# Causal multi-head attention, layernorm, top-1 expert layer, layernorm

A Trainium2 kernel in Tile, and a series of changes to it. Each change is traced through the code, then its result is given.

For 8 batches of 1024 tokens, `attention` walks units of one batch, one 128-query tile and one head. TensorE makes scores, probability transposes and value sums, ScalarE does the exponentials, and VectorE does reductions and PSUM copies. `finish_batch` normalises a batch's residual rows, stores them in `x1_seg` and computes router logits; after each four batches `route` gives every token a slot, grouped by expert and padded to 128, and scatters (token, weight) records to `slots`. The last loop gathers 128 tokens per slot tile, multiplies by that tile's expert weights, normalises and scatters rows to `out`. Tiles come from tagged pools with a fixed number of slots; dependencies on tiles, and the release of a slot after its last accessor, order the engines and the DMAs.

## The reference

~~~python
import numpy as np
import jax
import jax.numpy as jnp
def _softmax(x, axis=-1):
    return jax.nn.softmax(x, axis=axis)
def _gelu(x):
    return jax.nn.gelu(x, approximate=True)
def _silu(x):
    return jax.nn.silu(x)
def _sigmoid(x):
    return jax.nn.sigmoid(x)
def _layernorm(x, axis=-1, eps=1e-05):
    m = jnp.mean(x, axis=axis, keepdims=True)
    v = jnp.var(x, axis=axis, keepdims=True)
    return (x - m) / jnp.sqrt(v + eps)
def _scatter_add(tgt, idx, src, axis=0):
    return tgt.at[idx].add(src)
def _segment_sum(src, seg, n):
    return jax.ops.segment_sum(src, seg, n)
kernel_name = 'mk_seq_postln_d1_jaxref_r2_72dee5'
def setup_inputs(seed: int=0):
    np.random.seed(seed)
    _w = jnp.asarray
    def _L0_attn_setup():
        import jax, jax.numpy as jnp
        import numpy as np
        D_MODEL = 512
        NUM_HEADS = 16
        B, S = (1, 2048)
        key = jax.random.key(seed)
        kx, kq, kk, kv, ko = jax.random.split(key, 5)
        std = (1.0 / D_MODEL) ** 0.5
        def trunc(k):
            return std * jax.random.truncated_normal(k, -3.0, 3.0, (D_MODEL, D_MODEL), dtype=jnp.float32)
        return {'x': jax.random.normal(kx, (B, S, D_MODEL), dtype=jnp.float32), 'W_Q': trunc(kq), 'W_K': trunc(kk), 'W_V': trunc(kv), 'W_O': trunc(ko)}
    _L0_attn_in = _L0_attn_setup()
    def _L0_ffn_setup():
        import jax, jax.numpy as jnp
        import numpy as np
        B, S, D, E = (2, 1024, 512, 8)
        key = jax.random.key(seed)
        ks = jax.random.split(key, 5)
        x = jax.random.normal(ks[0], (B, S, D), dtype=jnp.float32)
        router_w = jax.random.normal(ks[1], (E, D), dtype=jnp.float32) * 0.02
        router_b = jnp.zeros((E,), dtype=jnp.float32)
        expert_w = jax.random.normal(ks[2], (E, D, D), dtype=jnp.float32) * 0.02
        expert_b = jnp.zeros((E, D), dtype=jnp.float32)
        return {'x': x, 'router_w': router_w, 'router_b': router_b, 'expert_w': expert_w, 'expert_b': expert_b}
    _L0_ffn_in = _L0_ffn_setup()
    _d = {'L0_attn_x': _L0_attn_in['x'], 'L0_attn_W_Q': _L0_attn_in['W_Q'], 'L0_attn_W_K': _L0_attn_in['W_K'], 'L0_attn_W_V': _L0_attn_in['W_V'], 'L0_attn_W_O': _L0_attn_in['W_O'], 'L0_ffn_router_w': _L0_ffn_in['router_w'], 'L0_ffn_router_b': _L0_ffn_in['router_b'], 'L0_ffn_expert_w': _L0_ffn_in['expert_w'], 'L0_ffn_expert_b': _L0_ffn_in['expert_b']}
    _x0 = _d['L0_attn_x']
    _d['L0_attn_x'] = jax.random.normal(jax.random.fold_in(jax.random.key(seed), 1), (8, 1024, 512), dtype=_x0.dtype)
    del _x0
    return _d
def reference(L0_attn_x, L0_attn_W_Q, L0_attn_W_K, L0_attn_W_V, L0_attn_W_O, L0_ffn_router_w, L0_ffn_router_b, L0_ffn_expert_w, L0_ffn_expert_b):
    def _L0_attn_ref(x, W_Q, W_K, W_V, W_O):
        import jax, jax.numpy as jnp
        import numpy as np
        D_MODEL = 512
        NUM_HEADS = 16
        B, S = (1, 2048)
        Bx, Sx, Dm = x.shape
        H = NUM_HEADS
        d_attn = Dm // H
        Q = x @ W_Q.T
        K = x @ W_K.T
        V = x @ W_V.T
        Q = Q.reshape(Bx, Sx, H, d_attn).transpose(0, 2, 1, 3)
        K = K.reshape(Bx, Sx, H, d_attn).transpose(0, 2, 1, 3)
        V = V.reshape(Bx, Sx, H, d_attn).transpose(0, 2, 1, 3)
        scale = 1.0 / jnp.sqrt(jnp.asarray(d_attn, dtype=x.dtype))
        attn = jnp.einsum('bhqd,bhkd->bhqk', Q, K) * scale
        causal = jnp.tril(jnp.ones((Sx, Sx), dtype=bool))
        attn = jnp.where(causal, attn, jnp.asarray(-jnp.inf, dtype=attn.dtype))
        probs = jax.nn.softmax(attn, axis=-1)
        y = jnp.einsum('bhqk,bhkd->bhqd', probs, V)
        y = y.transpose(0, 2, 1, 3).reshape(Bx, Sx, Dm)
        return y @ W_O.T
    def _L0_ffn_ref(x, router_w, router_b, expert_w, expert_b):
        import jax, jax.numpy as jnp
        import numpy as np
        B, S, D, E = (2, 1024, 512, 8)
        logits = jnp.einsum('bsd,ed->bse', x, router_w) + router_b
        probs = jax.nn.softmax(logits, axis=-1)
        weights = jnp.max(probs, axis=-1)
        top1 = jnp.argmax(probs, axis=-1)
        y_all = jnp.einsum('bsd,eod->bseo', x, expert_w) + expert_b
        y = jnp.take_along_axis(y_all, top1[:, :, None, None], axis=2)[:, :, 0, :]
        out = y * weights[:, :, None]
        return out
    x = L0_attn_x
    x = _layernorm(x + _L0_attn_ref(x, L0_attn_W_Q, L0_attn_W_K, L0_attn_W_V, L0_attn_W_O), axis=-1)
    x = _layernorm(x + _L0_ffn_ref(x, L0_ffn_router_w, L0_ffn_router_b, L0_ffn_expert_w, L0_ffn_expert_b), axis=-1)
    return x
_drawn_inputs = setup_inputs
def setup_inputs(seed=0):
    import zlib
    import numpy as np
    out = dict(_drawn_inputs(seed))
    spreads = {'L0_ffn_router_b': (0.0, 0.1), 'L0_ffn_expert_b': (0.0, 0.347)}
    factors = {}
    for name, (base, spread) in spreads.items():
        noise = np.random.default_rng([zlib.crc32(name.encode()), seed]).standard_normal(out[name].shape)
        drawn = base * np.exp(spread * noise) if base else spread * noise
        out[name] = jnp.asarray(drawn.astype(out[name].dtype))
    for name, factor in factors.items():
        out[name] = (out[name] * factor).astype(out[name].dtype)
    return out
~~~

## The kernel

This version passes the check below.

~~~python
import math
from contextlib import ExitStack
import concourse.bass as bass
import concourse.tile as tile
from concourse import mybir
from concourse._compat import with_exitstack
from concourse.masks import make_identity
F32 = mybir.dt.float32
BF16 = mybir.dt.bfloat16
I32 = mybir.dt.int32
AF = mybir.ActivationFunctionType
ALU = mybir.AluOpType
AX = mybir.AxisListType
PSUM = bass.MemoryType.PSUM
DRAM = bass.MemoryType.DRAM
P = 128
HD = 32
NSEG = 2
EPS = 1e-5
MASKED = -1e30
ROW = 128
@with_exitstack
def attn_moe_kernel(ctx: ExitStack, tc: tile.TileContext, x, xT, wqT, wkT, wvT, woT, rwT, rb, ewT, eb, out):
    nc = tc.nc
    B, S, D = x.shape
    E = rwT.shape[1]
    NH = D // HD
    NK = D // P
    HG = P // HD
    NQT = S // P
    TT = B * NQT
    TSEG = TT // NSEG
    SEG = TSEG * P
    BSEG = B // NSEG
    NTILE = (SEG + E * (P - 1)) // P
    NTOK = B * S
    scale = 1.0 / math.sqrt(HD)
    const = ctx.enter_context(tc.tile_pool(name="const", bufs=1))
    dram = ctx.enter_context(tc.tile_pool(name="dram", bufs=1, space=DRAM))
    ps_s = ctx.enter_context(tc.tile_pool(name="ps_s", bufs=2, space=PSUM))
    ps_1 = ctx.enter_context(tc.tile_pool(name="ps_1", bufs=3, space=PSUM))
    ps_v = ctx.enter_context(tc.tile_pool(name="ps_v", bufs=1, space=PSUM))
    def bank(name):
        return ps_1.tile([P, 512], F32, tag="bank", name=name)
    ident = const.tile([P, P], F32, name="ident")
    make_identity(nc, ident)
    ident_b = const.tile([P, P], BF16, name="ident_b")
    make_identity(nc, ident_b)
    cmask = const.tile([P, P], BF16, name="cmask")
    nc.gpsimd.memset(cmask, 0.0)
    nc.gpsimd.affine_select(
        out=cmask, in_=cmask, compare_op=ALU.is_ge, fill=MASKED, base=0,
        pattern=[[-1, P]], channel_multiplier=1,
    )
    before = const.tile([P, P], F32, name="before")
    nc.gpsimd.memset(before, 1.0)
    nc.gpsimd.affine_select(
        out=before, in_=before, compare_op=ALU.is_gt, fill=0.0, base=0,
        pattern=[[1, P]], channel_multiplier=-1,
    )
    ones = const.tile([P, P], F32, name="ones")
    nc.gpsimd.memset(ones, 1.0)
    eps = const.tile([P, 1], F32, name="eps")
    nc.gpsimd.memset(eps, EPS)
    rev_i = const.tile([P, E], I32, name="rev_i")
    nc.gpsimd.iota(rev_i, pattern=[[-1, E]], base=E, channel_multiplier=0)
    rev = const.tile([P, E], F32, name="rev")
    nc.vector.tensor_copy(rev, rev_i)
    first_i = const.tile([P, NTILE], I32, name="first_i")
    nc.gpsimd.iota(first_i, pattern=[[P, NTILE]], base=0, channel_multiplier=0)
    first = const.tile([P, NTILE], F32, name="first")
    nc.vector.tensor_copy(first, first_i)
    tok_i = const.tile([P, TT], I32, name="tok_i")
    nc.gpsimd.iota(tok_i, pattern=[[P, TT]], base=0, channel_multiplier=1)
    tok = const.tile([P, TT], F32, name="tok")
    nc.vector.tensor_copy(tok, tok_i)
    empty_i = const.tile([P, NTILE], I32, name="empty_i")
    nc.gpsimd.iota(empty_i, pattern=[[1, NTILE]], base=NTOK, channel_multiplier=NTILE)
    empty = const.tile([P, NTILE, 2], F32, name="empty")
    nc.gpsimd.memset(empty, 0.0)
    nc.vector.tensor_copy(empty[:, :, 0], empty_i)
    rw_sb = const.tile([P, NK, E], F32, name="rw_sb")
    nc.scalar.dma_start(out=rw_sb, in_=rwT.rearrange("(k p) e -> p k e", p=P))
    rb_sb = const.tile([P, E], F32, name="rb_sb")
    nc.scalar.dma_start(out=rb_sb, in_=rb.to_broadcast([P, E]))
    logits = const.tile([P, TT, E], F32, name="logits")
    x1_seg = [dram.tile([SEG, D], F32, name=f"x1_{s}", tag=f"x1_{s}") for s in range(NSEG)]
    slots = [dram.tile([NTILE * P, ROW], F32, name=f"slots_{s}", tag=f"slots_{s}") for s in range(NSEG)]
    records = [t.rearrange("(j p) c -> p j c", p=P)[:, :, 0:2] for t in slots]
    for s in range(NSEG):
        nc.scalar.dma_start(out=records[s], in_=empty)
    route_p = ctx.enter_context(tc.tile_pool(name="route", bufs=1))
    rec = [None] * NSEG
    gat = [None] * NSEG
    sca = [None] * NSEG
    exp_of = [None] * NSEG
    def tile3(name, shape, dt=F32):
        return route_p.tile(shape, dt, tag=name, name=name)
    def route(s):
        sh = [P, TSEG, E]
        lg = logits[:, s * TSEG : (s + 1) * TSEG, :]
        top = tile3("r_top", [P, TSEG])
        nc.vector.tensor_reduce(top, lg, AX.X, ALU.max)
        pr = tile3("r_pr", sh)
        nc.vector.tensor_tensor(pr, lg, top.unsqueeze(2).to_broadcast(sh), ALU.subtract)
        nc.scalar.activation(pr, pr, AF.Exp)
        den = tile3("r_den", [P, TSEG])
        nc.vector.tensor_reduce(den, pr, AX.X, ALU.add)
        nc.vector.reciprocal(den, den)
        nc.vector.tensor_tensor(pr, pr, den.unsqueeze(2).to_broadcast(sh), ALU.mult)
        token = tile3(f"r_token{s}", [P, 2 * TSEG + ROW - 2])
        nc.vector.memset(token[:, 2 * TSEG :], 0.0)
        token2 = token[:, : 2 * TSEG].rearrange("p (t c) -> p t c", c=2)
        nc.vector.tensor_copy(token2[:, :, 0], tok[:, s * TSEG : (s + 1) * TSEG])
        nc.vector.tensor_reduce(top, pr, AX.X, ALU.max)
        nc.vector.tensor_copy(token2[:, :, 1], top)
        oh = tile3("r_oh", sh)
        nc.vector.tensor_tensor(oh, pr, top.unsqueeze(2).to_broadcast(sh), ALU.is_equal)
        nc.vector.tensor_tensor(oh, oh, rev.unsqueeze(1).to_broadcast(sh), ALU.mult)
        nc.vector.tensor_reduce(top, oh, AX.X, ALU.max)
        hot = tile3("r_hot", sh)
        nc.vector.tensor_tensor(
            hot, rev.unsqueeze(1).to_broadcast(sh), top.unsqueeze(2).to_broadcast(sh), ALU.is_equal
        )
        n = TSEG * E
        hot2 = hot.rearrange("p t e -> p (t e)")
        rank_ps = bank(f"rank_ps_{s}")
        nc.tensor.matmul(rank_ps[:, :n], lhsT=before, rhs=hot2, start=True, stop=True)
        all_ps = bank(f"all_ps_{s}")
        nc.tensor.matmul(all_ps[:, :n], lhsT=ones, rhs=hot2, start=True, stop=True)
        each = tile3("r_each", sh)
        nc.vector.tensor_copy(each.rearrange("p t e -> p (t e)"), all_ps[:, :n])
        run = [tile3("r_run0", sh), tile3("r_run1", sh)]
        src, step, i = each, 1, 0
        while step < TSEG:
            dst = run[i % 2]
            nc.vector.tensor_copy(dst[:, :step, :], src[:, :step, :])
            nc.vector.tensor_tensor(
                dst[:, step:, :], src[:, step:, :], src[:, : TSEG - step, :], ALU.add
            )
            src, step, i = dst, step * 2, i + 1
        cnt_i = tile3("r_cnt_i", [P, E], I32)
        nc.vector.tensor_scalar_add(cnt_i, src[:, TSEG - 1, :], float(P - 1))
        nc.vector.tensor_scalar(
            cnt_i, cnt_i, 7, 7, ALU.logical_shift_right, ALU.logical_shift_left
        )
        cnt = tile3("r_cnt", [P, E])
        nc.vector.tensor_copy(cnt, cnt_i)
        end = tile3("r_end", [P, E])
        nc.vector.tensor_copy(end, cnt)
        for e in range(1, E):
            nc.vector.tensor_tensor(end[:, e : e + 1], end[:, e : e + 1], end[:, e - 1 : e], ALU.add)
        base = tile3("r_base", [P, E])
        nc.vector.tensor_tensor(base, end, cnt, ALU.subtract)
        pos = tile3("r_pos3", sh)
        nc.vector.tensor_tensor(pos, src, each, ALU.subtract)
        nc.vector.tensor_tensor(
            pos.rearrange("p t e -> p (t e)"), pos.rearrange("p t e -> p (t e)"), rank_ps[:, :n], ALU.add
        )
        nc.vector.tensor_tensor(pos, pos, base.unsqueeze(1).to_broadcast(sh), ALU.add)
        nc.vector.tensor_tensor(pos, pos, hot, ALU.mult)
        slot = tile3("r_slot", [P, TSEG])
        nc.vector.tensor_reduce(slot, pos, AX.X, ALU.add)
        slot_i = tile3(f"r_slot_i{s}", [P, TSEG], I32)
        nc.vector.tensor_copy(slot_i, slot)
        for t in range(TSEG):
            nc.gpsimd.indirect_dma_start(
                out=slots[s][:, :],
                out_offset=bass.IndirectOffsetOnAxis(ap=slot_i[:, t : t + 1], axis=0),
                in_=token[:, 2 * t : 2 * t + ROW],
                in_offset=None,
                bounds_check=P * NTILE - 1,
                oob_is_err=True,
            )
        sht = [P, NTILE, E]
        past = tile3("r_past", sht)
        nc.vector.tensor_tensor(
            past, first.unsqueeze(2).to_broadcast(sht), end.unsqueeze(1).to_broadcast(sht), ALU.is_ge
        )
        ex = tile3("r_ex", [P, NTILE])
        nc.vector.tensor_reduce(ex, past, AX.X, ALU.add)
        exp_of[s] = tile3(f"r_ex_i{s}", [P, NTILE], I32)
        nc.vector.tensor_scalar_min(exp_of[s], ex, float(E - 1))
        rec[s] = tile3(f"r_rec{s}", [P, NTILE, 2])
        nc.sync.dma_start(out=rec[s], in_=records[s])
        sca[s] = tile3(f"r_sca{s}", [P, NTILE], I32)
        nc.vector.tensor_copy(sca[s], rec[s][:, :, 0])
        gat[s] = tile3(f"r_gat{s}", [P, NTILE], I32)
        nc.vector.tensor_scalar(
            gat[s], rec[s][:, :, 0], -float(s * SEG), float(SEG - 1), ALU.add, ALU.min
        )
    def attention():
        with ExitStack() as st:
            pool = lambda name, bufs: st.enter_context(tc.tile_pool(name=name, bufs=bufs))
            wp, xp, qkv, hp = pool("w", 1), pool("xT", 1), pool("qkv", 2), pool("h", NQT + 1)
            prob, probT, work, small = pool("prob", 2), pool("probT", 2), pool("work", 2), pool("small", 4)
            w_sb = {}
            def load_w(name, w):
                w_sb[name] = wp.tile([P, NK, D], F32, tag=name, name=name)
                nc.sync.dma_start(out=w_sb[name], in_=w.rearrange("(k p) o -> p k o", p=P))
            load_w("wq", wqT)
            xT_sb, Q, K, V, H, MV = {}, {}, {}, {}, {}, {}
            def start_batch(b):
                xT_sb[b] = xp.tile([P, NK, S], F32, tag="xT", name=f"xT_{b}")
                nc.sync.dma_start(out=xT_sb[b], in_=xT[b].rearrange("(k p) s -> p k s", p=P))
                Q[b] = qkv.tile([P, NK, S], F32, tag="Q", name=f"Q_{b}")
                K[b] = qkv.tile([P, NK, S], F32, tag="K", name=f"K_{b}")
                V[b] = qkv.tile([P, NQT, D], F32, tag="V", name=f"V_{b}")
            def project(b, i):
                c, half = divmod(i, NQT // NK)
                n = S // (NQT // NK)
                cols = slice(half * n, half * n + n)
                for name, dst in (("wq", Q[b]), ("wk", K[b])):
                    ps = bank(f"ps_{name}_{b}_{i}")
                    for k in range(NK):
                        nc.tensor.matmul(
                            ps[:, :n], lhsT=w_sb[name][:, k, c * P : (c + 1) * P],
                            rhs=xT_sb[b][:, k, cols], start=(k == 0), stop=(k == NK - 1),
                        )
                    if name == "wq":
                        nc.scalar.activation(dst[:, c, cols], ps[:, :n], AF.Copy, scale=scale)
                    else:
                        nc.vector.tensor_copy(dst[:, c, cols], ps[:, :n])
                ps = bank(f"ps_wv_{b}_{i}")
                for k in range(NK):
                    nc.tensor.matmul(
                        ps[:, :D], lhsT=xT_sb[b][:, k, i * P : (i + 1) * P],
                        rhs=w_sb["wv"][:, k, :], start=(k == 0), stop=(k == NK - 1),
                    )
                nc.scalar.copy(V[b][:, i, :], ps[:, :D])
            pv, sums = {}, {}
            def scores(b, qt, h):
                g, r = h // HG, (h % HG) * HD
                n = (qt + 1) * P
                if h == 0:
                    H[b, qt] = hp.tile([P, D], F32, tag="h", name=f"h_{b}_{qt}")
                    nc.sync.dma_start(out=H[b, qt], in_=x[b, qt * P : (qt + 1) * P, :])
                    sums[b, qt] = small.tile([P, NH], F32, tag="sums", name=f"sums_{b}_{qt}")
                s_ps = ps_s.tile([P, S], F32, tag="s", name=f"s_{b}_{qt}_{h}")
                for c0 in range(0, n, 512):
                    c1 = min(n, c0 + 512)
                    last = c1 == n
                    nc.tensor.matmul(
                        s_ps[:, c0:c1], lhsT=Q[b][r : r + HD, g, qt * P : n],
                        rhs=K[b][r : r + HD, g, c0:c1], start=True, stop=not last,
                    )
                    if last:
                        nc.tensor.matmul(
                            s_ps[:, qt * P : n], lhsT=ident_b, rhs=cmask, start=False, stop=True
                        )
                neg = small.tile([P, 1], F32, tag="neg", name=f"neg_{b}_{qt}_{h}")
                nc.vector.tensor_reduce(neg, s_ps[:, :n], AX.X, ALU.max, negate=True)
                p_sb = prob.tile([P, S], F32, tag="p", name=f"p_{b}_{qt}_{h}")
                nc.scalar.activation(
                    p_sb[:, :n], s_ps[:, :n], AF.Exp, bias=neg, accum_out=sums[b, qt][:, h : h + 1]
                )
                return p_sb
            moved = [0]
            def flip(b, qt, h, p_sb):
                n = (qt + 1) * P
                pT = probT.tile([P, S], F32, tag="pT", name=f"pT_{b}_{qt}_{h}")
                for c0 in range(0, n, 512):
                    c1 = min(n, c0 + 512)
                    t_ps = bank(f"t_{b}_{qt}_{h}_{c0}")
                    for c in range(c0, c1, P):
                        nc.tensor.transpose(t_ps[:, c - c0 : c - c0 + P], p_sb[:, c : c + P], ident)
                    if moved[0] % 4 == 3:
                        nc.scalar.copy(pT[:, c0:c1], t_ps[:, : c1 - c0])
                    else:
                        nc.vector.tensor_copy(pT[:, c0:c1], t_ps[:, : c1 - c0])
                    moved[0] += 1
                return pT
            def values(b, qt, h, pT):
                if h == 0:
                    pv[b, qt] = ps_v.tile([P, NK, P], F32, tag="pv", name=f"pv_{b}_{qt}")
                g, r = h // HG, (h % HG) * HD
                for j in range(qt + 1):
                    nc.tensor.matmul(
                        pv[b, qt][r : r + HD, g, :], lhsT=V[b][:, j, h * HD : (h + 1) * HD],
                        rhs=pT[:, j * P : (j + 1) * P], start=(j == 0), stop=(j == qt),
                    )
                if h == NH - 1:
                    normalize(b, qt)
            def transposed(a, name):
                t_ps = bank(f"{name}_ps")
                for k in range(NK):
                    nc.tensor.transpose(t_ps[:, k * P : (k + 1) * P], a[:, k * P : (k + 1) * P], ident)
                aT = work.tile([P, NK, P], F32, tag="aT", name=name)
                nc.scalar.copy(aT.rearrange("p k t -> p (k t)"), t_ps)
                return aT
            ctx_sb = {}
            def normalize(b, qt):
                inv = small.tile([P, NH], F32, tag="inv", name=f"inv_{b}_{qt}")
                nc.vector.reciprocal(inv, sums.pop((b, qt)))
                wide = work.tile([P, D], F32, tag="wide", bufs=1, name=f"wide_{b}_{qt}")
                nc.gpsimd.tensor_copy(
                    wide.rearrange("p (h d) -> p h d", h=NH), inv.unsqueeze(2).to_broadcast([P, NH, HD])
                )
                invT = transposed(wide, f"invT_{b}_{qt}")
                c = work.tile([P, NK, P], F32, tag="ctx", name=f"ctx_{b}_{qt}")
                nc.vector.tensor_tensor(c, pv.pop((b, qt)), invT, ALU.mult)
                ctx_sb[b, qt] = c
            def output(b, qt):
                cT = ctx_sb.pop((b, qt))
                o_ps = bank(f"o_{b}_{qt}")
                for k in range(NK):
                    nc.tensor.matmul(
                        o_ps[:, :D], lhsT=cT[:, k, :], rhs=w_sb["wo"][:, k, :],
                        start=(k == 0), stop=(k == NK - 1),
                    )
                h = H[b, qt]
                nc.vector.tensor_tensor(h, o_ps[:, :D], h, ALU.add)
                if qt == 0:
                    MV[b] = small.tile([P, NQT, 2], F32, tag="mv", name=f"mv_{b}")
                stats = small.tile([P, 6], F32, tag="stats", name=f"stats_{b}_{qt}")
                nc.vector.bn_stats(stats, h)
                nc.vector.bn_aggr(MV[b][:, qt, :], stats)
            def finish_batch(b):
                rstd = small.tile([P, NQT], F32, tag="rstd", name=f"rstd_{b}")
                nc.scalar.activation(rstd, MV[b][:, :, 1], AF.Sqrt, bias=eps)
                nc.vector.reciprocal(rstd, rstd)
                for qt in range(NQT):
                    h, t = H.pop((b, qt)), b * NQT + qt
                    nc.gpsimd.tensor_scalar(
                        h, h, MV[b][:, qt, 0:1], rstd[:, qt : qt + 1], ALU.subtract, ALU.mult
                    )
                    s, ts = divmod(t, TSEG)
                    nc.sync.dma_start(out=x1_seg[s][ts * P : (ts + 1) * P, :], in_=h)
                    hT = transposed(h, f"hT_{b}_{qt}")
                    l_ps = bank(f"l_{b}_{qt}")
                    for k in range(NK):
                        nc.tensor.matmul(
                            l_ps[:, :E], lhsT=hT[:, k, :], rhs=rw_sb[:, k, :],
                            start=(k == 0), stop=(k == NK - 1),
                        )
                    nc.vector.tensor_tensor(logits[:, t, :], l_ps[:, :E], rb_sb, ALU.add)
                if (b + 1) % BSEG == 0:
                    route(b // BSEG)
            start_batch(0)
            load_w("wk", wkT)
            load_w("wv", wvT)
            load_w("wo", woT)
            for i in range(NQT):
                project(0, i)
            units = [(b, qt, h) for b in range(B) for qt in range(NQT) for h in range(NH)]
            p_sb, pT = {}, {}
            for i in range(len(units) + 2):
                if i < len(units):
                    b, qt, h = units[i]
                    if h == 0 and qt == 0 and b + 1 < B:
                        start_batch(b + 1)
                    p_sb[i] = scores(b, qt, h)
                if 1 <= i <= len(units):
                    pT[i - 1] = flip(*units[i - 1], p_sb.pop(i - 1))
                if i >= 2:
                    values(*units[i - 2], pT.pop(i - 2))
                if i < len(units):
                    if h == 4 and (b, qt) != (0, 0):
                        output(*((b, qt - 1) if qt else (b - 1, NQT - 1)))
                        if qt == 0:
                            finish_batch(b - 1)
                    if h == 8 and b + 1 < B:
                        project(b + 1, qt)
            output(B - 1, NQT - 1)
            finish_batch(B - 1)
    attention()
    ep = ctx.enter_context(tc.tile_pool(name="ew", bufs=1))
    ew_sb = ep.tile([P, E, NK, D], F32, name="ew_sb")
    for e in range(E):
        eng = nc.sync if e % 2 == 0 else nc.scalar
        eng.dma_start(out=ew_sb[:, e], in_=ewT[e].rearrange("(k p) o -> p k o", p=P))
    eb_sb = ep.tile([1, E, D], F32, name="eb_sb")
    nc.sync.dma_start(out=eb_sb.rearrange("p e o -> p (e o)"), in_=eb)
    gp = ctx.enter_context(tc.tile_pool(name="gather", bufs=4))
    fp = ctx.enter_context(tc.tile_pool(name="ffn", bufs=3))
    todo = [(s, j) for s in range(NSEG) for j in range(NTILE)]
    def fetch(s, j):
        g = gp.tile([P, D], F32, tag="g", name=f"g_{s}_{j}")
        nc.gpsimd.indirect_dma_start(
            out=g,
            out_offset=None,
            in_=x1_seg[s][:, :],
            in_offset=bass.IndirectOffsetOnAxis(ap=gat[s][:, j : j + 1], axis=0),
            bounds_check=SEG - 1,
            oob_is_err=True,
        )
        e = nc.values_load(
            exp_of[s][0:1, j : j + 1],
            engines=[mybir.EngineType.PE],
            min_val=0,
            max_val=E - 1,
            skip_runtime_bounds_check_because="a count of at most E, cut to E - 1",
        )
        return g, e
    def expert(s, j, g, e):
        t_ps = bank(f"gT_ps_{s}_{j}")
        for k in range(NK):
            nc.tensor.transpose(t_ps[:, k * P : (k + 1) * P], g[:, k * P : (k + 1) * P], ident)
        gT = fp.tile([P, NK, P], F32, tag="gT", name=f"gT_{s}_{j}")
        nc.scalar.copy(gT.rearrange("p k t -> p (k t)"), t_ps)
        y_ps = ps_s.tile([P, S], F32, tag="s", name=f"y_{s}_{j}")
        for k in range(NK):
            nc.tensor.matmul(
                y_ps[:, :D], lhsT=gT[:, k, :],
                rhs=ew_sb[:, bass.ds(e, 1), k, :].rearrange("p a o -> p (a o)"),
                start=(k == 0), stop=False,
            )
        nc.tensor.matmul(
            y_ps[:, :D], lhsT=ones[0:1, :],
            rhs=eb_sb[:, bass.ds(e, 1), :].rearrange("p a o -> p (a o)"), start=False, stop=True,
        )
        h = fp.tile([P, D], F32, tag="y", name=f"yh_{s}_{j}")
        nc.vector.scalar_tensor_tensor(h, y_ps[:, :D], rec[s][:, j, 1:2], g, ALU.mult, ALU.add)
        stats = fp.tile([P, 6], F32, tag="stats", name=f"ystats_{s}_{j}")
        nc.vector.bn_stats(stats, h)
        mv = fp.tile([P, 2], F32, tag="mv", name=f"ymv_{s}_{j}")
        nc.vector.bn_aggr(mv, stats)
        rstd = fp.tile([P, 1], F32, tag="rstd", name=f"yrstd_{s}_{j}")
        nc.scalar.activation(rstd, mv[:, 1:2], AF.Sqrt, bias=eps)
        nc.vector.reciprocal(rstd, rstd)
        nc.vector.tensor_scalar(h, h, mv[:, 0:1], rstd, ALU.subtract, ALU.mult)
        nc.gpsimd.indirect_dma_start(
            out=out,
            out_offset=bass.IndirectOffsetOnAxis(ap=sca[s][:, j : j + 1], axis=0),
            in_=h,
            in_offset=None,
            bounds_check=NTOK - 1,
            oob_is_err=False,
        )
    AHEAD = 2
    got = [fetch(*u) for u in todo[:AHEAD]]
    for i, u in enumerate(todo):
        if i + AHEAD < len(todo):
            got.append(fetch(*todo[i + AHEAD]))
        expert(*u, *got[i])
def kernel(L0_attn_x, L0_attn_W_Q, L0_attn_W_K, L0_attn_W_V, L0_attn_W_O,
           L0_ffn_router_w, L0_ffn_router_b, L0_ffn_expert_w, L0_ffn_expert_b):
    import numpy as np
    import concourse.bacc as bacc
    from concourse.bass_utils import run_bass_kernel_spmd
    x = np.asarray(L0_attn_x)
    ew = np.asarray(L0_ffn_expert_w)
    arrays = {
        "x": x,
        "xT": x.transpose(0, 2, 1),
        "wqT": np.asarray(L0_attn_W_Q).T,
        "wkT": np.asarray(L0_attn_W_K).T,
        "wvT": np.asarray(L0_attn_W_V).T,
        "woT": np.asarray(L0_attn_W_O).T,
        "rwT": np.asarray(L0_ffn_router_w).T,
        "rb": np.asarray(L0_ffn_router_b).reshape(1, -1),
        "ewT": ew.transpose(0, 2, 1),
        "eb": np.asarray(L0_ffn_expert_b).reshape(1, -1),
    }
    nc = bacc.Bacc("TRN2", target_bir_lowering=False, num_devices=1)
    ins, args = {}, []
    for name, a in arrays.items():
        a = np.ascontiguousarray(a)
        ins[f"in_{name}"] = a
        args.append(nc.dram_tensor(f"in_{name}", a.shape, mybir.dt.from_np(a.dtype), kind="ExternalInput").ap())
    b, s, d = x.shape
    args.append(nc.dram_tensor("out_0", (b * s, d), F32, kind="ExternalOutput").ap())
    with tile.TileContext(nc) as tc:
        attn_moe_kernel(tc, *args)
    r = run_bass_kernel_spmd(nc, [ins], core_ids=[0])
    return r.results[0]["out_0"].reshape(b, s, d)
~~~

## The check

Each version is built for the chip and then run in the instruction-level simulator with its race detector on. The run must end, and the outputs must be finite and agree with the reference within bounds. A version can fail by a data race (a PSUM bank conflict among them), a semaphore race, a deadlock, NaN or inf, wrong values, a read of memory that it has not written, or a refusal by the build. The simulator fills memory that was never written with NaN and refuses most reads of bytes that still belong to an earlier tile. Tile gives a tile its slot at its first write; tiles of one tag take their slots in the order in which the code first writes them, while other ready work may be reordered; a deadlock over slots is found when the kernel is built.

## Change 1, to the kernel above

~~~diff
--- before.py
+++ after.py
@@ -85,10 +85,11 @@
     nc.scalar.dma_start(out=rb_sb, in_=rb.to_broadcast([P, E]))
     logits = const.tile([P, TT, E], F32, name="logits")
     x1_seg = [dram.tile([SEG, D], F32, name=f"x1_{s}", tag=f"x1_{s}") for s in range(NSEG)]
-    slots = [dram.tile([NTILE * P, ROW], F32, name=f"slots_{s}", tag=f"slots_{s}") for s in range(NSEG)]
-    records = [t.rearrange("(j p) c -> p j c", p=P)[:, :, 0:2] for t in slots]
+    slots = [dram.tile([P * NTILE, 2], F32, name=f"slots_{s}", tag=f"slots_{s}") for s in range(NSEG)]
     for s in range(NSEG):
-        nc.scalar.dma_start(out=records[s], in_=empty)
+        nc.scalar.dma_start(
+            out=slots[s].rearrange("(p j) c -> p (j c)", p=P), in_=empty.rearrange("p j c -> p (j c)")
+        )
     route_p = ctx.enter_context(tc.tile_pool(name="route", bufs=1))
     rec = [None] * NSEG
     gat = [None] * NSEG
@@ -108,12 +109,10 @@
         nc.vector.tensor_reduce(den, pr, AX.X, ALU.add)
         nc.vector.reciprocal(den, den)
         nc.vector.tensor_tensor(pr, pr, den.unsqueeze(2).to_broadcast(sh), ALU.mult)
-        token = tile3(f"r_token{s}", [P, 2 * TSEG + ROW - 2])
-        nc.vector.memset(token[:, 2 * TSEG :], 0.0)
-        token2 = token[:, : 2 * TSEG].rearrange("p (t c) -> p t c", c=2)
-        nc.vector.tensor_copy(token2[:, :, 0], tok[:, s * TSEG : (s + 1) * TSEG])
+        token = tile3("r_token", [P, TSEG, 2])
+        nc.vector.tensor_copy(token[:, :, 0], tok[:, s * TSEG : (s + 1) * TSEG])
         nc.vector.tensor_reduce(top, pr, AX.X, ALU.max)
-        nc.vector.tensor_copy(token2[:, :, 1], top)
+        nc.vector.tensor_copy(token[:, :, 1], top)
         oh = tile3("r_oh", sh)
         nc.vector.tensor_tensor(oh, pr, top.unsqueeze(2).to_broadcast(sh), ALU.is_equal)
         nc.vector.tensor_tensor(oh, oh, rev.unsqueeze(1).to_broadcast(sh), ALU.mult)
@@ -161,13 +160,21 @@
         nc.vector.tensor_tensor(pos, pos, hot, ALU.mult)
         slot = tile3("r_slot", [P, TSEG])
         nc.vector.tensor_reduce(slot, pos, AX.X, ALU.add)
-        slot_i = tile3(f"r_slot_i{s}", [P, TSEG], I32)
+        slot_i = tile3("r_slot_i", [P, TSEG], I32)
         nc.vector.tensor_copy(slot_i, slot)
+        hi_i = tile3("r_hi_i", [P, TSEG], I32)
+        nc.vector.tensor_single_scalar(hi_i, slot_i, 7, ALU.logical_shift_right)
+        hi = tile3("r_hi", [P, TSEG])
+        nc.vector.tensor_copy(hi, hi_i)
+        row = tile3("r_row", [P, TSEG])
+        nc.vector.scalar_tensor_tensor(row, hi, -float(P), slot, ALU.mult, ALU.add)
+        row_i = tile3(f"r_row_i{s}", [P, TSEG], I32)
+        nc.vector.scalar_tensor_tensor(row_i, row, float(NTILE), hi, ALU.mult, ALU.add)
         for t in range(TSEG):
             nc.gpsimd.indirect_dma_start(
                 out=slots[s][:, :],
-                out_offset=bass.IndirectOffsetOnAxis(ap=slot_i[:, t : t + 1], axis=0),
-                in_=token[:, 2 * t : 2 * t + ROW],
+                out_offset=bass.IndirectOffsetOnAxis(ap=row_i[:, t : t + 1], axis=0),
+                in_=token[:, t, :],
                 in_offset=None,
                 bounds_check=P * NTILE - 1,
                 oob_is_err=True,
@@ -182,7 +189,9 @@
         exp_of[s] = tile3(f"r_ex_i{s}", [P, NTILE], I32)
         nc.vector.tensor_scalar_min(exp_of[s], ex, float(E - 1))
         rec[s] = tile3(f"r_rec{s}", [P, NTILE, 2])
-        nc.sync.dma_start(out=rec[s], in_=records[s])
+        nc.sync.dma_start(
+            out=rec[s].rearrange("p j c -> p (j c)"), in_=slots[s].rearrange("(p j) c -> p (j c)", p=P)
+        )
         sca[s] = tile3(f"r_sca{s}", [P, NTILE], I32)
         nc.vector.tensor_copy(sca[s], rec[s][:, :, 0])
         gat[s] = tile3(f"r_gat{s}", [P, NTILE], I32)
~~~

The change packs `slots` into two-column rows in partition-major order, scatters through a newly computed `row_i`, and gives `r_token` and `r_slot_i` one buffer for both segments. Two things are to be checked: whether `row_i` names the row at which `rec` later reads that slot's record, and whether segment 1's writes to `r_token` land only after segment 0's scatters have read it.

`slot` numbers 128 rows per tile, so slot 128*j + p is partition p of tile j. The shift by 7 gives `hi` = j, then `row` = slot - 128*j = p, and `row_i` = 39*p + j, because `NTILE` = (4096 + 8*127) // 128 = 39. `rec` is loaded through `"(p j) c -> p (j c)"`, which puts row 39*p + j at partition p, column j. The two agree. The largest index is 39*127 + 38 = 4991, equal to `P * NTILE - 1`, and every value is exact in fp32. `empty` fills all 4992 rows in the same layout, and `token[:, t, :]` and a row are both two floats.

`route_p` has `bufs=1`, so segment 1's `r_token` takes the one slot only after segment 0's last accessors, its 32 scatters, are done. Those wait on `token`, `row_i` and the `empty` write, all earlier in the code, so no circle forms. `r_slot_i` is read only by the shift; the scatters' indices, `r_row_i{s}`, have a slot per segment. The load of `rec` follows the scatters through `slots[s]`.

Verdict: it passes the check.

Result: the version passed the check.

## Change 2, on top of change 1

This one passes the check and is taken as given; a later change starts from it.

~~~diff
--- before.py
+++ after.py
@@ -18,7 +18,6 @@
 NSEG = 2
 EPS = 1e-5
 MASKED = -1e30
-ROW = 128
 @with_exitstack
 def attn_moe_kernel(ctx: ExitStack, tc: tile.TileContext, x, xT, wqT, wkT, wvT, woT, rwT, rb, ewT, eb, out):
     nc = tc.nc
~~~

## Change 3, to the kernel above

~~~diff
--- before.py
+++ after.py
@@ -272,12 +272,11 @@
                 return pT
             def values(b, qt, h, pT):
                 if h == 0:
-                    pv[b, qt] = ps_v.tile([P, NK, P], F32, tag="pv", name=f"pv_{b}_{qt}")
-                g, r = h // HG, (h % HG) * HD
+                    pv[b, qt] = ps_v.tile([P, D], F32, tag="pv", name=f"pv_{b}_{qt}")
                 for j in range(qt + 1):
                     nc.tensor.matmul(
-                        pv[b, qt][r : r + HD, g, :], lhsT=V[b][:, j, h * HD : (h + 1) * HD],
-                        rhs=pT[:, j * P : (j + 1) * P], start=(j == 0), stop=(j == qt),
+                        pv[b, qt][:, h * HD : (h + 1) * HD], lhsT=pT[:, j * P : (j + 1) * P],
+                        rhs=V[b][:, j, h * HD : (h + 1) * HD], start=(j == 0), stop=(j == qt),
                     )
                 if h == NH - 1:
                     normalize(b, qt)
~~~

The change makes `pT` the stationary operand and `V` the moving one in `values`, so `pv` becomes a `[P, D]` tile with queries on partitions. Two things are to be checked: whether `normalize` and `output` read `pv` in the shape and axis order now written, and whether each head's `start` in the shared bank leaves the other heads' finished columns intact.

With `lhsT=pT[:, j * P : (j + 1) * P]` the output's partitions are queries, so `pv` holds query p, feature f at [p, f], 512 values per partition. `normalize` still builds `invT` by `transposed(wide, ...)`, where [p, k, t] is the inverse sum of query t for head 4k + p//32. `nc.vector.tensor_tensor(c, pv.pop((b, qt)), invT, ALU.mult)` pairs 512 elements per partition in order, so c[p, k, t] is query p's feature 128k + t times an inverse sum of query t. `output` then passes `cT[:, k, :]` as `lhsT`, which contracts over partitions. These are now queries, while `w_sb["wo"][:, k, :]` has features there, and row t of `o_ps` stands for a feature instead of a query.

Each head writes 32 columns of one 2 KiB bank. The Trainium skill's page "PSUM — Partial Sum Buffer" says that a starting matmul clears the bank's written bits and not its bytes. Each head ends at `j == qt` before the next starts, so finished columns survive.

The first place breaks: `h` receives finite sums that are not the attention output.

Verdict: it gives wrong values.

Result: the version gave wrong values.

~~~text
output 0 (8, 1024, 512): relative error 2.093e-01 (under 2e-2 is asked for); farthest at (5, 0, 476): 1.6470822095870972 for -2.814870595932007
~~~

## Change 4, on top of change 1

~~~diff
--- before.py
+++ after.py
@@ -201,7 +201,7 @@
     def attention():
         with ExitStack() as st:
             pool = lambda name, bufs: st.enter_context(tc.tile_pool(name=name, bufs=bufs))
-            wp, xp, qkv, hp = pool("w", 1), pool("xT", 1), pool("qkv", 2), pool("h", NQT + 1)
+            wp, xp, qkv, hp = pool("w", 1), pool("xT", 1), pool("qkv", 2), pool("h", NQT + 2)
             prob, probT, work, small = pool("prob", 2), pool("probT", 2), pool("work", 2), pool("small", 4)
             w_sb = {}
             def load_w(name, w):
@@ -281,15 +281,26 @@
                 return pT
             def values(b, qt, h, pT):
                 if h == 0:
-                    pv[b, qt] = ps_v.tile([P, NK, P], F32, tag="pv", name=f"pv_{b}_{qt}")
-                g, r = h // HG, (h % HG) * HD
+                    pv[b, qt] = ps_v.tile([P, D], F32, tag="pv", name=f"pv_{b}_{qt}")
                 for j in range(qt + 1):
                     nc.tensor.matmul(
-                        pv[b, qt][r : r + HD, g, :], lhsT=V[b][:, j, h * HD : (h + 1) * HD],
-                        rhs=pT[:, j * P : (j + 1) * P], start=(j == 0), stop=(j == qt),
+                        pv[b, qt][:, h * HD : (h + 1) * HD], lhsT=pT[:, j * P : (j + 1) * P],
+                        rhs=V[b][:, j, h * HD : (h + 1) * HD], start=(j == 0), stop=(j == qt),
                     )
                 if h == NH - 1:
                     normalize(b, qt)
+            ctx_sb = {}
+            def normalize(b, qt):
+                inv = small.tile([P, NH], F32, tag="inv", name=f"inv_{b}_{qt}")
+                nc.vector.reciprocal(inv, sums[b, qt])
+                c = work.tile([P, D], F32, tag="ctx", name=f"ctx_{b}_{qt}")
+                nc.vector.tensor_tensor(
+                    c.rearrange("p (h d) -> p h d", h=NH),
+                    pv.pop((b, qt)).rearrange("p (h d) -> p h d", h=NH),
+                    inv.unsqueeze(2).to_broadcast([P, NH, HD]),
+                    ALU.mult,
+                )
+                ctx_sb[b, qt] = c
             def transposed(a, name):
                 t_ps = bank(f"{name}_ps")
                 for k in range(NK):
@@ -297,20 +308,8 @@
                 aT = work.tile([P, NK, P], F32, tag="aT", name=name)
                 nc.scalar.copy(aT.rearrange("p k t -> p (k t)"), t_ps)
                 return aT
-            ctx_sb = {}
-            def normalize(b, qt):
-                inv = small.tile([P, NH], F32, tag="inv", name=f"inv_{b}_{qt}")
-                nc.vector.reciprocal(inv, sums.pop((b, qt)))
-                wide = work.tile([P, D], F32, tag="wide", bufs=1, name=f"wide_{b}_{qt}")
-                nc.gpsimd.tensor_copy(
-                    wide.rearrange("p (h d) -> p h d", h=NH), inv.unsqueeze(2).to_broadcast([P, NH, HD])
-                )
-                invT = transposed(wide, f"invT_{b}_{qt}")
-                c = work.tile([P, NK, P], F32, tag="ctx", name=f"ctx_{b}_{qt}")
-                nc.vector.tensor_tensor(c, pv.pop((b, qt)), invT, ALU.mult)
-                ctx_sb[b, qt] = c
             def output(b, qt):
-                cT = ctx_sb.pop((b, qt))
+                cT = transposed(ctx_sb.pop((b, qt)), f"cT_{b}_{qt}")
                 o_ps = bank(f"o_{b}_{qt}")
                 for k in range(NK):
                     nc.tensor.matmul(
~~~

The change accumulates `pv` with queries on partitions, scales it by a broadcast `inv` in `normalize`, transposes the context in `output`, drops `wide`, and gives pool `h` one more buffer. Two things are to be checked: whether `cT` reaches the `wo` matmul with context features on partitions, and whether each head's `start` preserves the columns of `pv` that earlier heads finished.

`pv` is [query, feature], and head h fills columns 32h to 32h + 31. `sums[b, qt][:, h]` is that head's exponential sum per query, also on query partitions, so the broadcast `inv` scales each 32-column group by its own head's inverse. `output` passes this [P, D] tile to `transposed`, whose four 128 x 128 transposes give aT[p, k, t] = c[t, 128k + p]. `cT[:, k, :]` therefore has features 128k + p on partitions, the rows that `w_sb["wo"][:, k, :]` holds, and queries as columns.

All 16 heads share one 2 KiB bank. By the Trainium skill's page "PSUM — Partial Sum Buffer", a starting matmul clears written bits over the bank while the data stays. `values` closes head h at `j == qt` before head h + 1 issues `j == 0`, and accesses to one bank of a tile keep code order. A finished head is never added to again, only read by `normalize`, so its columns remain.

In SBUF the tenth `h` buffer costs 2,048 bytes per partition and the dropped `wide` returns 2,048, so the pools' total is unchanged.

Verdict: it passes the check.

Result: the version passed the check.

## Change 5, on top of change 4

~~~diff
--- before.py
+++ after.py
@@ -18,7 +18,6 @@
 NSEG = 2
 EPS = 1e-5
 MASKED = -1e30
-ROW = 128
 @with_exitstack
 def attn_moe_kernel(ctx: ExitStack, tc: tile.TileContext, x, xT, wqT, wkT, wvT, woT, rwT, rb, ewT, eb, out):
     nc = tc.nc
@@ -201,7 +200,7 @@
     def attention():
         with ExitStack() as st:
             pool = lambda name, bufs: st.enter_context(tc.tile_pool(name=name, bufs=bufs))
-            wp, xp, qkv, hp = pool("w", 1), pool("xT", 1), pool("qkv", 2), pool("h", NQT + 2)
+            wp, xp, qkv, hp = pool("w", 1), pool("xT", 1), pool("qkv", 2), pool("h", NQT + 1)
             prob, probT, work, small = pool("prob", 2), pool("probT", 2), pool("work", 2), pool("small", 4)
             w_sb = {}
             def load_w(name, w):
~~~

The change deletes the constant `ROW` and reduces the `h` pool from `NQT + 2` buffers to `NQT + 1`. Two things are to be checked: whether `NQT + 1` slots cover every `H` tile live until `finish_batch` releases the previous batch's, and whether no remaining expression evaluates `ROW`.

`H[b, qt]` is first written at `h == 0` of its query tile and last read in `finish_batch(b)`, by the store to `x1_seg` and by `transposed(h, ...)`. `finish_batch(b)` stands at `h == 4` of unit (b + 1, 0), directly after `output(b, 7)`. The live tiles there are eight of batch b and `H[b + 1, 0]`, nine in all, and `NQT + 1` is nine.

The tenth tile, `H[b + 1, 1]`, is loaded twelve units later and takes the slot of `H[b, 0]`. The readers of `H[b, 0]` wait for `rstd`, hence for `MV[b]`, whose last column comes from `output(b, 7)`. All of these stand before that load and none uses its data, so the slot is returned without a circle.

`slots` is shaped `[P * NTILE, 2]`, `token` is `[P, TSEG, 2]` and the scatter reads `token[:, t, :]`. A row and its source are both two floats wide, and no remaining line names `ROW`, so the deletion leaves no lookup to fail. The smaller `h` pool also frees 2,048 bytes per partition.

Verdict: it passes the check.

Result: the version passed the check.

## Change 6, on top of change 2

~~~diff
--- before.py
+++ after.py
@@ -200,7 +200,7 @@
     def attention():
         with ExitStack() as st:
             pool = lambda name, bufs: st.enter_context(tc.tile_pool(name=name, bufs=bufs))
-            wp, xp, qkv, hp = pool("w", 1), pool("xT", 1), pool("qkv", 2), pool("h", NQT + 1)
+            wp, xp, qkv, hp = pool("w", 1), pool("xT", 1), pool("qkv", 2), pool("h", NQT + 2)
             prob, probT, work, small = pool("prob", 2), pool("probT", 2), pool("work", 2), pool("small", 4)
             w_sb = {}
             def load_w(name, w):
@@ -280,12 +280,11 @@
                 return pT
             def values(b, qt, h, pT):
                 if h == 0:
-                    pv[b, qt] = ps_v.tile([P, NK, P], F32, tag="pv", name=f"pv_{b}_{qt}")
-                g, r = h // HG, (h % HG) * HD
+                    pv[b, qt] = ps_v.tile([P, D], F32, tag="pv", name=f"pv_{b}_{qt}")
                 for j in range(qt + 1):
                     nc.tensor.matmul(
-                        pv[b, qt][r : r + HD, g, :], lhsT=V[b][:, j, h * HD : (h + 1) * HD],
-                        rhs=pT[:, j * P : (j + 1) * P], start=(j == 0), stop=(j == qt),
+                        pv[b, qt][:, h * HD : (h + 1) * HD], lhsT=pT[:, j * P : (j + 1) * P],
+                        rhs=V[b][:, j, h * HD : (h + 1) * HD], start=(j == 0), stop=(j == qt),
                     )
                 if h == NH - 1:
                     normalize(b, qt)
~~~

The change swaps the matmul operands in `values` so that `pv` is a `[P, D]` tile with queries on partitions, and gives the `h` pool one more buffer. Two things are to be checked: whether `normalize` combines `pv` with `invT` in matching shape and axis order, and whether the pools, with the extra `h` buffer beside `wide`, fit in SBUF.

`pv` now has queries on partitions, while `invT`, from `transposed(wide, ...)`, has features there. `normalize` multiplies the two and `output` contracts the product over partitions, so the context would be wrong if the kernel ran. The pools are laid out while the kernel is built, so their fit is met first.

Each tile takes a multiple of 32 bytes per partition. `const` holds 5,664 bytes and `route` 11,712. `w` is 4 x 8,192 = 32,768, `xT` is 16,384 and `qkv` is 6 x 16,384 = 98,304. `h` is now 10 x 2,048 = 20,480; `prob` and `probT` take 8,192 each. `work` keeps `wide` once and `aT` and `ctx` twice, 10,240. The sum is 211,936.

The Trainium skill's page "SBUF — State Buffer" gives 224 - 16 = 208 KiB usable, 212,992 bytes, so no more than 1,056 remain. `small` comes last with four buffers each of `sums` 64, `neg` 32, `inv` 64, `mv` 64, `stats` 32 and `rstd` 32, which is 4 x 288 = 1,152 bytes. It cannot be placed.

Verdict: the build refuses it.

Result: the version was refused by the build.

~~~text
ValueError: Not enough space for pool "small" with 1.125 kb per partition, max_allocated=0 in MemoryType.SB. There was 0.875 kb per partition left
  Pool allocated at kernel.py:202
  line 471, in kernel: attn_moe_kernel(tc, *args)
~~~

## Change 7, to the kernel above

~~~diff
--- before.py
+++ after.py
@@ -161,8 +161,16 @@
         nc.vector.tensor_tensor(pos, pos, hot, ALU.mult)
         slot = tile3("r_slot", [P, TSEG])
         nc.vector.tensor_reduce(slot, pos, AX.X, ALU.add)
-        slot_i = tile3(f"r_slot_i{s}", [P, TSEG], I32)
+        slot_i = tile3("r_slot_i", [P, TSEG], I32)
         nc.vector.tensor_copy(slot_i, slot)
+        hi_i = tile3("r_hi_i", [P, TSEG], I32)
+        nc.vector.tensor_single_scalar(hi_i, slot_i, 7, ALU.logical_shift_right)
+        hi = tile3("r_hi", [P, TSEG])
+        nc.vector.tensor_copy(hi, hi_i)
+        row = tile3("r_row", [P, TSEG])
+        nc.vector.scalar_tensor_tensor(row, hi, -float(P), slot, ALU.mult, ALU.add)
+        row_i = tile3(f"r_row_i{s}", [P, TSEG], I32)
+        nc.vector.scalar_tensor_tensor(row_i, row, float(NTILE), hi, ALU.mult, ALU.add)
         for t in range(TSEG):
             nc.gpsimd.indirect_dma_start(
                 out=slots[s][:, :],
~~~

The change adds arithmetic in `route` that derives `hi`, `row` and `row_i` from `slot_i`, and moves `slot_i` to a tag shared by both segments. Two things are to be checked: whether the index the scatter uses agrees with the row order in which `records` reads `slots`, and whether segment 1's write of `slot_i` waits for segment 0's scatters.

The scatter's offset is still `slot_i[:, t : t + 1]`, and `slots` keeps `NTILE * P` rows. `slot` is 128*j + p for partition p of tile j, and `records` reads through `"(j p) c -> p j c"`, which puts row 128*j + p at partition p, column j. Index and reader agree. The new `row_i`, equal to 39*p + j, is written and never read, so it moves no record.

`route_p` has `bufs=1`, so both segments' `r_slot_i` tiles share one slot. Segment 0's tile has the shift into `hi_i` and 32 scatters as readers, and the slot is released only when all have finished. Segment 1's `nc.vector.tensor_copy(slot_i, slot)` waits for that release. Segment 0's scatters need `token`, `slot_i` and the `empty` write, all earlier in the code, so the wait ends. `token` still has a tile per segment.

The added tiles cost five times 128 bytes per partition and the shared `r_slot_i` returns 128. The printed pools reach 212,320 of about 212,800 bytes, so they fit.

Verdict: it passes the check.

Result: the version passed the check.
